# A change to a kernel

A Trainium2 kernel in raw Bass. Each change is traced through the code before it is run; then its result is given, and at the end why.

## The inputs

From the reference program:

~~~python
kernel_name = 'mk_decoder_postln_d1_seqx_r8_faa8b7'
~~~

The reference program's inputs, by name, type and shape:

~~~text
x: float32 [8, 256, 128]
ctx_1024: float32 [8, 256, 128]
L0_attn_ln_w: float32 [128]
L0_attn_ln_b: float32 [128]
L0_attn_W_in: float32 [128, 580]
L0_attn_dt_bias: float32 [4]
L0_attn_A_log: float32 [4]
L0_attn_D: float32 [4]
L0_attn_rms_w: float32 [256]
L0_attn_W_out: float32 [256, 128]
L0_xattn_Wq: float32 [128, 128]
L0_xattn_bq: float32 [128]
L0_xattn_Wk: float32 [128, 128]
L0_xattn_bk: float32 [128]
L0_xattn_Wv: float32 [128, 128]
L0_xattn_bv: float32 [128]
L0_xattn_Wo: float32 [128, 128]
L0_xattn_bo: float32 [128]
L0_ffn_gate_kernel: float32 [128, 8]
L0_ffn_w0: float32 [8, 128, 512]
L0_ffn_w1: float32 [8, 128, 512]
L0_ffn_wo: float32 [8, 512, 128]
~~~

## The kernel

This version passes the check below. Parts that the changes do not touch are left out, as marked.

~~~python
from contextlib import ExitStack
import itertools
import numpy as np
import concourse.bass as bass
from concourse import mybir
F32 = mybir.dt.float32
F32R = mybir.dt.float32r
I32 = mybir.dt.int32
U32 = mybir.dt.uint32
BF16 = mybir.dt.bfloat16
ACT = mybir.ActivationFunctionType
ALU = mybir.AluOpType
AX_X = mybir.AxisListType.X
P = 128
B = 8
S = 256
D = 128
NT = B * S // P
TPS = S // P
# ... lines 20 to 26 left out
AH = 16
HD = D // AH
GJ = 4
GR = AH // GJ
RING = 4
NP = 4
PAIRS_B = AH // 2
NPAIR = PAIRS_B * B
LEAD = 13
NE = 8
FF = 512
FC = FF // P
BANK = 512
TOPK = 2
T = B * S
SLOT_TILES = TOPK * T // P + NE - 1
LT = T // P
PAIRS = T * TOPK
FULL_BATCHES = (5, 7)
FULL_TILES = [-(-(b * S * TOPK - NE * (P - 1)) // P) for b in FULL_BATCHES]
LAST_PART = len(FULL_BATCHES)
PART_BATCHES = (*FULL_BATCHES, B)
TILE_GROUPS = [slice(t, u) for t, u in zip([0, *FULL_TILES], [*FULL_TILES, SLOT_TILES])]
ROW, ROW_CODE, ROW_WEIGHT = D + 2, D, D + 1
EXPERT_ROWS = T + P
SLOT_ROWS = P + NE * EXPERT_ROWS
W_HEAD, W_REST, W_OUT, W_ALL = 0, 2 * FF, 4 * FF, 6 * FF
W_RING = NT * D // FF
PIECES = 3 * NE
XG, AHEAD = 8, 4
LAST_ADDED = SLOT_TILES - 3
XT, TURNED_AHEAD, DOWN_LAG, HS = 3, 2, 3, 3
SCALE = 1.0 / float(np.sqrt(np.float32(HD)))
LEADS_IN = 33
FIRST_TILES, FIRST_PACE, PACE = 7, 3, 4
GROUP = 4
TURNED_SUMS = 2
END_TILES, END_BY_ACT = (0, 2, 6, 10, 14, 16), 12
END_LAST = len(END_TILES) - 2
LAGS = (('load_queries', 12), ('query', 11), ('turn_x1', 10), ('mix_norm', 9), ('mix_residual', 7), ('mix_project', 7), ('turn_mixed', 6))
TILE_LAGS = (('mix_square', 5), ('mix', 3), ('mix_matrix', 0), ('mix_exps', -1), ('scale_inputs', -5), ('mask_decays', -3), ('load_sums', -10))
ALL_MAXIMA = NPAIR - LEAD
# ... lines 69 to 74 stand in the diff
    return [slice(e - w, e) for e, w in zip(ends, widths)], ends[-1]
(IDENT, W_IN, LN_W, LN_B, DT_BIAS), N_FIRST = columns(P, DIN, 1, 1, NH)
(W_K, W_V, B_Q, B_K, B_V), N_KV = columns(D, D, 1, 1, D)
(ROPE_CS, W_O_MIX, A_LOG), N_MIX = columns(2 * TPS * 2 * ROPE, 2 * D, NH)
(CAUSAL, BELOW, ABOVE, EXPERT_OFFSET, W_Q, W_O, B_O, D_SKIP, RMS_W, GATE, MASK, CODES, SPARE, IOTA, ROW_BASE, FULL_BASE), N_REST = columns(
    P, P, P, 1, D, D, D, NH, 2, NE, NE, B * TOPK * TPS, SLOT_TILES, SLOT_TILES, 1, 1)
Y_RING = 6
class Queue:
    def __init__(self, engine):
        self.engine, self.reached = engine, {}
    def wait_ge(self, sem, value):
        if self.reached.get(id(sem), 0) < value:
            self.engine.wait_ge(sem, value)
            self.reached[id(sem)] = value
class Own:
    def __init__(self, queue, sem):
        self.queue, self.sem, self.n = queue, sem, 0
    def step(self, instruction):
        instruction.then_inc(self.sem, 1)
        self.n += 1
    def settle(self):
        self.queue.wait_ge(self.sem, self.n)
class Bank:
    def __init__(self, queue):
        self.queue, self.sem, self.value = queue, None, 0
    def freed_at(self, sem, value):
        self.sem, self.value = sem, value
# ... lines 102 to 107 stand in the diff
    for stage, lag in LAGS:
        for b in range(B):
            if n == tile_step(TPS * b + TPS - 1) + lag:
                yield stage, b
                if stage == "query":
                    yield "load_keys", b
    for stage, lag in TILE_LAGS:
        for t in range(NT):
            if n == tile_step(t) + lag:
                yield stage, t
def after_attention(n):
    for (stage, lag), sooner in zip(AFTER, SOONER):
        for b in range(B):
            if n == PAIRS_B * (b + 1) + 1 + (sooner if b >= SOON_FROM else lag):
                yield from stage(b)
def whole(name):
    return lambda b: ((name, b),)
def half(name, part):
    return lambda b: ((name, b, part),)
READY = ("rank_chosen", "gate_top", "turn_heads", "out_project", "divide")
AFTER = (
    (lambda b: (("rank_chosen", b), ("place_chosen", b)), 15),
    (whole("gate_top"), 9),
    (whole("choose"), 10),
    (whole("split_x2"), 8),
    (whole("x2_norm"), 7),
    (whole("out_project"), 6),
    (whole("turn_heads"), 5),
    (half("divide", 1), 3),
    (half("divide", 0), 2),
    (half("evacuate", 1), 0),
)
SOONER = (10, 9, 9, 7, 6, 5, 4, 3, 2, 0)
SOON_FROM = B - 2
CHOSEN_BY_POOL = 3
COUNTED = PAIRS_B * FULL_BATCHES[0] + 1 + 15
END_HALVES = {
    0: (("silu_table",), ("weigh", NPAIR // 2 - 1, 0), ("split_x2", B - 2)),
    1: (("weigh", NPAIR // 2 - 1, 1), ("evacuate", B - 1, 1)),
# ... lines 147 to 204 left out
def tiles_step(n):
# ... lines 206 to 208 left out
    if n == NPAIR - 4:
        for i in range(AHEAD):
            yield "load_tile", i
    if n == NPAIR - 2:
# ... lines 213 to 215 left out
def middle_order():
    piece = 0
    for n in range(FIRST_STEP, NPAIR):
        quad, odd = divmod(n, 2)
        exps = n if 0 <= n < NPAIR else None
        maxima = n + LEAD if 0 <= n + LEAD < NPAIR else None
        if exps is not None or maxima is not None:
            yield "scores", exps, maxima
        if exps is not None:
            yield "exps", exps
        if maxima is not None:
            yield "maxima", maxima
        for stage, lag in (("split_maxima", SPLIT_LAG), ("maxima_out", ROWS_LAG)):
            b, late = divmod(n + LEAD + 1 - lag, PAIRS_B)
# ... lines 230 to 233 left out
        if 0 <= weighed < NPAIR // 2:
# ... lines 235 to 250 left out
        elif n % PAIRS_B == GR - 1:
# ... lines 252 to 265 left out
SIGNALS = (
# ... lines 267 to 270 left out
    "q_mm max_mm nmax nm_split nm_t nm_out exp_mm probs av_mm av_lo av_hi heads_t o_norm o_t oT wo_mm "
# ... lines 272 to 280 left out
def build(nc, A, out):
    ctx = ExitStack()
    with ctx:
        def sb(name, shape, dt=F32):
            return ctx.enter_context(nc.sbuf_tensor(name, shape, dt))
        psum = ctx.enter_context(nc.psum_tensor("banks", [P, 8, BANK], F32))
        def bank(n, k=1):
# ... lines 288 to 290 left out
        TE, V, C, G = nc.tensor, nc.vector, nc.scalar, nc.gpsimd
# ... lines 292 to 295 left out
        causal, after, before = rest[:, CAUSAL], rest[:, BELOW], rest[:, ABOVE]
# ... lines 297 to 436 left out
        def maxima_of(n):
            return bank(6, 2) if second_slot(n) else MAXIMA
# ... lines 439 to 450 left out
        def tile_ready(i):
            return 3 * sum(i >= n for n in FULL_TILES) + ADDRESSED
# ... lines 453 to 460 left out
        def sync_program():
# ... lines 462 to 469 left out
            load_tiles(x_in, "x", 12, 4, a["rows3"])
            load_tiles(ctx_in, "ctx_1024", 8, 8, a["ctx_g1"])
            SY.dma_start(rest[:, :], A["rest"]).then_inc(a["w_rest"], 16)
            q.wait_ge(s["consts_g"], ZO_SET)
            for i, dram in enumerate((q_dram, k_dram)):
                SY.dma_start(dram.rearrange("b p c q -> p c b q")[:, 3],
                             zo[:, i, :].unsqueeze(1).to_broadcast([P, B, S])).then_inc(a["init_dram"], 16)
            q.wait_ge(s["consts_g"], ZEROS_SET)
            SY.dma_start(slots_dram[0:P, :], zeros[:, :]).then_inc(a["init_dram"], 16)
            def keys_values(b):
                slot = b % 2
                head, rest = (split_qk[:, slot, i, :].bitcast(F32) for i in range(2))
                q.wait_ge(s["split_hi"], b + 1)
                SY.dma_start(k_dram[b, :, 0:3:2, :], head.unsqueeze(1).to_broadcast([P, 2, S])).then_inc(a[f"kw{slot}"], 16)
                q.wait_ge(s["split_lo"], b + 1)
                SY.dma_start(k_dram[b, :, 1, :], rest).then_inc(a[f"kw{slot}"], 16)
            def query(b):
                slot = b % 2
                head, rest = (split_qk[:, slot, i, :].bitcast(F32) for i in range(2))
                q.wait_ge(s["split_hi"], B + b + 1)
                q.wait_ge(s["split_lo"], B + b + 1)
                SY.dma_start(q_dram[b, :, 0:2, :], head.unsqueeze(1).to_broadcast([P, 2, S])).then_inc(a[f"qw{slot}"], 16)
                SY.dma_start(q_dram[b, :, 2, :], rest).then_inc(a[f"qw{slot}"], 16)
            def load_keys(b):
                r = b % RING
                q.wait_ge(a[f"kw{b % 2}"], 32 * (b // 2 + 1))
                q.wait_ge(a["init_dram"], INIT)
                q.wait_ge(s["exp_mm"], PAIRS_B * (b - RING + 1))
                for j in range(GJ):
                    src = k_dram[b, 32 * j:32 * j + 32].rearrange("(r d) c q -> (d c) r q", r=GR)
                    SY.dma_start(keys[32 * j:32 * j + 32, r, :, :].bitcast(F32), src).then_inc(a[f"kr{r}"], 16)
            def load_queries(b):
                r = b % RING
                q.wait_ge(a[f"qw{b % 2}"], 32 * (b // 2 + 1))
                q.wait_ge(a["init_dram"], INIT)
                q.wait_ge(s["exp_mm"], PAIRS_B * (b - RING + 1))
                for j in range(GJ):
                    src = q_dram[b, 32 * j:32 * j + 32].rearrange("(r d) c q -> (d c) r q", r=GR)
                    SY.dma_start(queries[32 * j:32 * j + 32, r, :, :].bitcast(F32), src).then_inc(a[f"qr{r}"], 16)
# ... lines 509 to 515 stand in the diff
                SY.dma_start(cs_dram, cs_rows[:, :]).then_inc(a["cs_out"], 16)
            def load_sums(t):
                if t < TURNED_SUMS:
                    return
                q.wait_ge(a["cs_out"], 16)
                q.wait_ge(s["decay"], t - 3)
                src = cs_dram[NH * t:NH * (t + 1)].rearrange("(o h) l -> o (h l)", o=1).to_broadcast([P, NH * P])
                SY.dma_start(cs_wide[:, t % 4].rearrange("p h l -> p (h l)"), src).then_inc(a[f"cs{t % 4}"], 16)
            def clear_rows(e):
                q.wait_ge(s["steps_v"], 3 * LAST_PART + USED)
                at = SY.value_load(clear_at[0:1, e:e + 1], min_val=0, max_val=SLOT_ROWS - P)
                SY.dma_start(slots_dram[bass.ds(at, P), :], zeros[:, :]).then_inc(a["init_dram"], 16)
            def load_tile(i):
                q.wait_ge(s["steps_v"], tile_ready(i))
                for r in range(2):
                    batches = range(r, PART_BATCHES[sum(i >= n for n in FULL_TILES)], 2)
                    q.wait_ge(a[f"slots{r}"], 16 * len(batches) * TOPK * TPS)
                q.wait_ge(a["init_dram"], INIT + 16 * NE * (i >= FULL_TILES[-1]))
                q.wait_ge(s["exp_mm"], PAIRS_B * (FULL_BATCHES[0] + 1))
                q.wait_ge(s["y_x2"], i - XG + 1)
                at = SY.value_load(tile_at[0:1, 1, i:i + 1], min_val=0, max_val=SLOT_ROWS - P)
                SY.dma_start(xg[:, i % XG, :], slots_dram[bass.ds(at, P), :]).then_inc(a[f"g{i % XG}"], 16)
            def load_weights(n):
                e, i = divmod(n, 3)
                r = n % W_RING
                q.wait_ge(s["x1"], NT)
                q.wait_ge(s["q_mm"], B)
                q.wait_ge(a["qw0"], 32 * B // 2)
                q.wait_ge(a["qw1"], 32 * B // 2)
                q.wait_ge(s["w_lo"], n - W_RING + 1)
                if i < 2:
                    SY.dma_start(w_raw[:, r, :], A[f"L0_ffn_w{i}"][e]).then_inc(a[f"e{r}"], 16)
                else:
                    SY.dma_start(w_raw[:, r, :].rearrange("p (c d) -> p c d", c=FC),
                                 A["L0_ffn_wo"][e].rearrange("(c p) d -> p c d", p=P)).then_inc(a[f"e{r}"], 16)
            stages = dict(keys_values=keys_values, query=query, load_keys=load_keys, load_queries=load_queries,
                          maxima_out=maxima_out, load_weights=load_weights, sums=sums, load_sums=load_sums,
                          clear_rows=clear_rows, load_tile=load_tile)
            for order in (front_order, middle_order):
                for stage, *at in order():
# ... lines 556 to 565 left out
        def tensor_program():
# ... lines 567 to 593 left out
                q.wait_ge(s["split_lo"], b)
                TE.matmul(bank(7)[:, 0:S], wk[:, :], cT[:, slot, :], start=True, stop=True).then_inc(s["kv_mm"], 1)
                for k in range(TPS):
                    m = TE.matmul(bank(6)[:, S + k * P:S + (k + 1) * P], cT[:, slot, k * P:(k + 1) * P], wv[:, :],
                                  start=True, stop=True)
                m.then_inc(s["kv_mm"], 1)
            def turn_bc(g):
                q.wait_ge(s["rot"], GROUP // TPS * (g + 1))
                q.wait_ge(s["proj"], NT)
                q.wait_ge(s["dts"], NT)
                for i in range(2):
                    m = TE.transpose(bank(g)[:, i * P:(i + 1) * P],
                                     rot[:, i, GROUP * g:GROUP * (g + 1), :].rearrange("p t n -> p (t n)"), ident)
                m.then_inc(s["bc_t"], 1)
            def unread(k, n=S):
                q.wait_ge(s["proj"], NT)
                q.wait_ge(s["dts"], NT)
                for _ in range(k):
                    TE.matmul(bank(5)[:, 0:n], ident, w_in[:, 0:n], start=True, stop=True)
            def sums():
                q.wait_ge(s["steps_v"], A_READY)
                q.wait_ge(s["valsb"], NT)
                q.wait_ge(s["split_lo"], B)
                a_flat = a_raw[:, :, :].rearrange("p t h -> p (t h)")
                TE.matmul(bank(6)[0:NT * NH, 0:P], a_flat, causal, start=True, stop=True)
                TE.matmul(bank(7)[:, 0:NT * NH], after, a_flat, start=True, stop=True).then_inc(s["steps_pe"], 1)
                unread(1, P)
                q.wait_ge(s["steps_a"], CS_SET)
                TE.transpose(bank(6)[:, P:P + NT * NH], cs_rows[:, :], ident[0:NT * NH, 0:NT * NH]).then_inc(s["steps_pe"], 1)
                unread(1, P)
                q.wait_ge(s["steps_a"], CS_SET + 2)
                for t in range(TURNED_SUMS):
                    for h in range(NH):
                        m = TE.transpose(sums_turned(t)[:, h * P:(h + 1) * P], cs[:, t, h:h + 1].to_broadcast([P, P]), ident)
                    m.then_inc(s["steps_pe"], 1)
            def unread_step(n):
                if n < 0:
                    q.wait_ge(s["score"], GROUP)
                    for _ in range(1 + (n >= -9)):
# ... lines 633 to 643 stand in the diff
                for _ in range(1 + (n > 4 and n % PAIRS_B < GR)):
                    TE.matmul(AV[:, S:2 * S], ident, kv[:, 0:S], start=True, stop=True)
            def unread_in_mix(width):
                mix_bank.wait()
                TE.matmul(MIX[:, 0:width], ident, kv[:, 0:width], start=True, stop=True)
            def score_tiles():
                q.wait_ge(s["bcT"], NT // GROUP)
                for t in range(NT):
                    at, g = in_group(t)
                    m = TE.matmul(bank(t % GROUP)[:, g * P:(g + 1) * P], bcT[at, g, 0, :], bcT[at, g, 1, :],
                                  start=True, stop=True, tile_position=(at.start, 0))
                m.then_inc(s["score_mm"], 1)
            def mix_matrix(t):
                b, k = divmod(t, TPS)
                if k == 0:
                    at, _ = in_group(t + 1)
                    q.wait_ge(s["steps_a"], DEC_SET)
                    q.wait_ge(s["xdec"], b + 1)
                    mix_bank.wait()
                    TE.matmul(MIX[at, 0:DI], rot[:, 0, t, :], xdec[:, b % 2].rearrange("p h c -> p (h c)"),
                              start=True, stop=True, tile_position=(0, at.start)).then_inc(s["state_mm"], 1)
                    mix_bank.freed_at(s["state"], b + 1)
            def mix(t):
                b, k = divmod(t, TPS)
                r, ring = t % 3, t % 4
                q.wait_ge(s["y_sum"], t)
                q.wait_ge(s["steps_a"], DEC_SET)
                if k == 1:
                    at, g = in_group(t)
                    q.wait_ge(s["state"], b + 1)
                    TE.matmul(Y_SUMS[:, DI:2 * DI], bcT[at, g, 1, :], state[at, :], start=True, stop=True,
                              tile_position=(at.start, 0)).then_inc(s["off_mm"], 1)
                q.wait_ge(s["mat"], t + 1)
                q.wait_ge(s["xdt"], t + 1)
                for h in range(NH):
                    for rows in COLUMN_HALVES:
                        m = TE.matmul(Y_SUMS[rows, h * HP:(h + 1) * HP], decay[:, r, h, rows], xdt[:, ring, h, :],
                                      start=True, stop=True, tile_position=(0, rows.start))
                m.then_inc(s["y_mm"], 1)
# ... lines 683 to 693 left out
                q.wait_ge(s["yT"], b + 1)
                q.wait_ge(s["consts_g"], W_OUT_SET)
                mix_bank.wait()
                for k in range(TPS):
                    for c in range(2):
                        m = TE.matmul(MIX[:, k * D:(k + 1) * D], yT[:, k, c, :], w_out[:, c, :], start=c == 0, stop=c == 1)
                m.then_inc(s["out_mm"], 1)
                mix_bank.freed_at(s["r1"], TPS * (b + 1))
            def turn_x1(b):
                q.wait_ge(s["x1"], TPS * b + 2)
                mix_bank.wait()
                for k in range(TPS):
                    m = TE.transpose(MIX[:, k * P:(k + 1) * P], x1[:, TPS * b + k, :], ident)
                m.then_inc(s["x1_t"], 1)
                mix_bank.freed_at(s["x1T"], b + 1)
            def query(b):
                mix_bank.wait()
                q.wait_ge(s["x1T"], b + 1)
                TE.matmul(MIX[:, S:2 * S], wq[:, :], x1T[:, :], start=True, stop=True).then_inc(s["q_mm"], 1)
                mix_bank.freed_at(s["split_lo"], B + b + 1)
            def maximum(n, k, i):
                b, pr = divmod(n, PAIRS_B)
                ring, (r, half) = b % RING, divmod(pr, 2)
                j = 2 * half + i
                rows_j = slice(32 * j, 32 * j + 32)
                return TE.matmul(maxima_of(n)[:, i * BANK + k * S:i * BANK + (k + 1) * S],
                                 queries[rows_j, ring, r, k * P:(k + 1) * P], keys[rows_j, ring, r, :],
                                 start=True, stop=True, tile_position=(32 * j, 0))
            def exponent(n, k, i):
                b, pr = divmod(n, PAIRS_B)
                ring, (r, half) = b % RING, divmod(pr, 2)
                j = 2 * half + i
                rows_j = slice(32 * j, 32 * j + 32)
                return TE.matmul(EXPS[:, i * BANK + k * S:i * BANK + (k + 1) * S],
                                 keys[rows_j, ring, r, k * P:(k + 1) * P], queries[rows_j, ring, r, :],
                                 start=True, stop=True, tile_position=(32 * j, 0))
            def scores(n, later):
                if later is not None:
                    b = later // PAIRS_B
# ... lines 733 to 739 stand in the diff
                    q.wait_ge(s["score"], GROUP)
                if n is not None:
                    b = n // PAIRS_B
# ... lines 743 to 748 stand in the diff
                            m = exponent(n, k, i)
                            if last:
# ... lines 751 to 757 stand in the diff
                misc.wait()
                for k in range(TPS):
                    m = TE.transpose(MISC[0:2 * AH, k * P:(k + 1) * P],
                                     nm_parts[:, k].rearrange("p j i r -> p (j i r)").bitcast(F32), ident)
                m.then_inc(s["nm_t"], 1)
                misc.freed_at(s["nm_out"], b + 1)
            def weigh(quad, k):
                b, r = divmod(quad, GR)
                if k == 0:
                    q.wait_ge(s["probs"], 2 * quad + 2)
                    q.wait_ge(s["steps_v"], AV_ZERO)
                    q.wait_ge(s["av_lo"], (quad // 2 + 1) // 2)
                    q.wait_ge(s["av_hi"], quad // 2 // 2)
                for j in range(GJ):
                    m = TE.matmul(AV[32 * j:32 * j + HD + 1, r % 2 * S:(r % 2 + 1) * S],
                                  vals[:, TPS * b + k, GR * j + r, :], probs(2 * quad + j // 2)[:, j % 2, k, :],
                                  start=k == 0, stop=k == 1, tile_position=(0, 32 * j))
                if k == 1:
                    m.then_inc(s["av_mm"], 1)
            def divide(b, half):
                q.wait_ge(s["av_lo"], b + 1)
                q.wait_ge(s["av_hi"], b + 1)
                misc.wait()
                for g in range(4):
                    m = TE.transpose(MISC[:, g * P:(g + 1) * P], avT[:, g * S + half * P:g * S + (half + 1) * P], ident)
                m.then_inc(s["heads_t"], 1)
                misc.freed_at(s["o_norm"], TPS * b + half + 1)
            def turn_heads(b):
                q.wait_ge(s["o_norm"], TPS * b + 2)
                misc.wait()
                for k in range(TPS):
                    m = TE.transpose(MISC[:, k * P:(k + 1) * P], o_sb[:, k, :], ident)
                m.then_inc(s["o_t"], 1)
                misc.freed_at(s["oT"], b + 1)
            def out_project(b):
                misc.wait()
                q.wait_ge(a["w_rest"], W_REST_N)
                for k in range(TPS):
                    TE.matmul(MISC[:, k * P:(k + 1) * P], causal[0:1, :], bo[0:1, :], start=True, stop=False)
                    if k == 0:
                        q.wait_ge(s["oT"], b + 1)
                    m = TE.matmul(MISC[:, k * P:(k + 1) * P], oT[:, k * P:(k + 1) * P], wo[:, :], start=False, stop=True)
                m.then_inc(s["wo_mm"], 1)
                misc.freed_at(s["r2"], b + 1)
            def split_x2(b):
                misc.wait()
                if b < B - 2:
                    unread(2)
                q.wait_ge(s["x2"], TPS * b + 2)
                for k in range(TPS):
                    m = TE.transpose(MISC[:, k * P:(k + 1) * P], x2[:, TPS * b + k, :], ident)
                m.then_inc(s["x2_t"], 1)
                misc.freed_at(s["x2T"], b + 1)
            def gate_top(b):
                misc.wait()
                q.wait_ge(s["x2T"], b + 1)
                for k in range(TPS):
                    for rows in COLUMN_HALVES:
                        m = TE.matmul(MISC[rows, k * NE:(k + 1) * NE], x2T[:, k * P + rows.start:k * P + rows.stop], gate[:, :],
                                      start=True, stop=True, tile_position=(0, rows.start))
                m.then_inc(s["gate_mm"], 1)
                misc.freed_at(s["logit"], b + 1)
            def rank_chosen(b):
                q.wait_ge(s["chosen"], b + 1)
                q.wait_ge(s["consts_g"], ROUTE_CONSTS)
                misc.wait()
                for t in range(TPS):
                    for u in range(t):
                        TE.matmul(MISC[:, t * NE:(t + 1) * NE], ones_b[:, :], chosen[:, u, :], start=u == 0, stop=False)
                    TE.matmul(MISC[:, t * NE:(t + 1) * NE], before_b[:, :], chosen[:, t, :], start=t == 0, stop=True)
                for t in range(TPS):
                    m = TE.matmul(MISC[:, TPS * NE:(TPS + 1) * NE], ones_b[:, :], chosen[:, t, :],
                                  start=t == 0, stop=t == TPS - 1)
                m.then_inc(s["rank_mm"], 1)
                misc.freed_at(s["counted"], b + 1)
            def rank_tiles(part):
# ... lines 834 to 840 stand in the diff
                if part:
                    misc.freed_at(s["steps_v"], 3 * part + SELECTED)
            def place_tiles(part):
                at, tiles_of = tile_sums(part)[1], TILE_GROUPS[part]
                q.wait_ge(s["steps_v"], 3 * part + SELECTED)
                if part:
                    misc.wait()
                    misc.freed_at(s["steps_v"], 3 * part + ADDRESSED)
                TE.matmul(at[:, 0, :], rest[:, EXPERT_OFFSET], to_slots[:, tiles_of], start=True, stop=True)
# ... lines 850 to 856 stand in the diff
            expert_at = {}
            def expert_of(i):
                q.wait_ge(s["steps_v"], tile_ready(i))
                expert_at[i] = TE.value_load(tile_at[0:1, 0, i:i + 1], min_val=0, max_val=(NE - 1) * W_ALL)
            def up(i):
                q.wait_ge(s["xT_hi"], i + 1)
                q.wait_ge(s["xT_lo"], i + 1)
                q.wait_ge(s["hid"], i - 1)
                q.wait_ge(s["w_lo"], PIECES)
                if i == 1:
                    q.wait_ge(s["probs"], NPAIR)
                for n, (xh, c) in enumerate(((0, W_HEAD), (0, W_REST), (1, W_HEAD))):
                    for j in range(2):
                        m = TE.matmul(up_bank(i, j), xT[:, i % XT, xh, :],
                                      all_weights[:, c + j * FF:][:, bass.ds(expert_at[i], FF)], start=n == 0, stop=n == 2)
                    if n == 1 and i + 1 < SLOT_TILES:
                        expert_of(i + 1)
                m.then_inc(s["up_mm"], 1)
            def turn_hidden(i):
                slot = i % 2
                q.wait_ge(s["hid"], i + 1)
                q.wait_ge(s["av_lo"], B)
                q.wait_ge(s["av_hi"], B)
                q.wait_ge(s["hsT_lo"], i if i < TURNED_ALONE else i - 1)
                if i == TURNED_ALONE:
                    misc.wait()
                for c in range(FC):
                    m = TE.transpose(hidden_bank(i)[:, c * P:(c + 1) * P], hid[:, slot, c * P:(c + 1) * P], ident)
                m.then_inc(s["turn_mm"], 1)
            def down(i):
                slot = i % HS
                yb, _ = shared(i)
                q.wait_ge(s["hsT_hi"], i + 1)
                q.wait_ge(s["hsT_lo"], i + 1)
                q.wait_ge(s["xT_lo"], min(i + 2 * TURNED_AHEAD + 1, SLOT_TILES))
                q.wait_ge(s["y_add"], i - 1)
                for c in range(FC):
                    w = all_weights[:, W_OUT + 2 * c * D:][:, bass.ds(expert_at[i], 2 * D)]
                    TE.matmul(yb[:, 0:2 * D], hsT[:, slot, 0, c * P:(c + 1) * P], w, start=c == 0, stop=False)
# ... lines 896 to 912 left out
        def vector_program():
# ... lines 914 to 999 left out
                    q.wait_ge(s["off_mm"], b + 1)
                    q.wait_ge(s["steps_a"], DEC_SET)
                    own.step(V.tensor_tensor(
                        yoff[:, :].rearrange("p (h c) -> p h c", h=NH), Y_SUMS[:, DI:2 * DI].rearrange("p (h c) -> p h c", h=NH),
                        ecs[:, t, :].unsqueeze(2).to_broadcast([P, NH, HP]), ALU.mult))
                    own.settle()
                    q.wait_ge(s["skip"], t + 1)
                    own.step(V.tensor_tensor(yoff[:, :], yoff[:, :], add, ALU.add))
                    own.settle()
                    add = yoff[:, :]
                q.wait_ge(s["skip"], t + 1)
                q.wait_ge(s["yT_t"], b - 1)
                q.wait_ge(s["sq"], TPS * (b - 1))
                V.tensor_tensor(y[:, bb, k, :], Y_SUMS[:, 0:DI], add, ALU.add).then_inc(s["y_sum"], 1)
            def mix_residual(b):
                bb = b % 2
                q.wait_ge(s["rms"], b + 1)
                q.wait_ge(s["out_mm"], b + 1)
                q.wait_ge(s["x1"], TPS * (b - 1))
                for k in range(TPS):
                    V.scalar_tensor_tensor(r1[:, bb, k, :], MIX[:, k * D:(k + 1) * D], rms[:, bb, k:k + 1],
                                           x_in[:, TPS * b + k, :], ALU.mult, ALU.add).then_inc(s["r1"], 1)
                q.wait_ge(s["r1"], TPS * (b + 1))
                for k in range(TPS):
                    own.step(V.bn_stats(st1[:, k, :], r1[:, bb, k, :]))
                own.settle()
                for k in range(TPS):
                    V.bn_aggr(mv1[:, bb, k, :], st1[:, k, :]).then_inc(s["ln1_var"], 1)
            def mix_norm(b):
                bb = b % 2
                q.wait_ge(s["ln1"], b + 1)
                for k in range(TPS):
                    V.tensor_scalar(x1[:, TPS * b + k, :], r1[:, bb, k, :], mv1[:, bb, k, 0:1], rs1[:, bb, k:k + 1],
                                    ALU.subtract, ALU.mult).then_inc(s["x1"], 1)
            def query(b):
                slot = b % 2
                q.wait_ge(s["split_hi"], B + b + 1)
                V.scalar_tensor_tensor(split_qk[:, slot, 1, :], MIX[:, S:2 * S], kv[:, B_Q],
                                       split_qk[:, slot, 0, :].bitcast(F32), ALU.add, ALU.subtract).then_inc(s["split_lo"], 1)
            def maxima(n):
# ... lines 1040 to 1049 stand in the diff
                    q.wait_ge(s["heads_t"], TPS * b)
                    q.wait_ge(a["init_dram"], INIT)
                    V.tensor_copy(avT[:, BANK:], AV).then_inc(s["av_hi"], 1)
            def divide(b, half):
                av = MISC.rearrange("p (r j c) -> p r j c", r=GR, c=32)
                q.wait_ge(s["heads_t"], TPS * b + half + 1)
                q.wait_ge(s["o_norm"], TPS * b + half)
                own.step(V.reciprocal(rec[:, :].rearrange("p (r j) -> p r j", r=GR), av[:, :, :, HD]))
                own.settle()
                q.wait_ge(s["o_t"], b)
                V.tensor_tensor(o_sb[:, half, :].rearrange("p (j r d) -> p r j d", r=GR, d=HD), av[:, :, :, 0:HD],
                                rec[:, :].rearrange("p (r j) -> p r j", r=GR).unsqueeze(3).to_broadcast([P, GR, GJ, HD]),
                                ALU.mult).then_inc(s["o_norm"], 1)
            def out_project(b):
                q.wait_ge(s["wo_mm"], b + 1)
                q.wait_ge(s["x1"], TPS * (b + 1))
                q.wait_ge(s["x2"], TPS * b)
                V.tensor_tensor(r2, MISC[:, 0:S].rearrange("p (k d) -> p k d", k=TPS), x1[:, TPS * b:TPS * b + TPS, :],
                                ALU.add).then_inc(s["r2"], 1)
                q.wait_ge(s["r2"], b + 1)
                for k in range(TPS):
                    own.step(V.bn_stats(st2[:, k, :], r2[:, k, :]))
                own.settle()
                for k in range(TPS):
                    V.bn_aggr(mv2[:, k, :], st2[:, k, :]).then_inc(s["ln2_var"], 1)
            def x2_norm(b):
                q.wait_ge(s["ln2"], b + 1)
                q.wait_ge(s["r1"], TPS * (b + 1))
                for k in range(TPS):
                    V.tensor_scalar(x2[:, TPS * b + k, :], r2[:, k, :], mv2[:, k, 0:1], rs2[:, k:k + 1],
                                    ALU.subtract, ALU.mult).then_inc(s["x2"], 1)
            def gate_top(b):
                q.wait_ge(s["gate_mm"], b + 1)
                V.tensor_copy(logit[:, :, :].rearrange("p t e -> p (t e)"), MISC[:, 0:TPS * NE]).then_inc(s["logit"], 1)
                q.wait_ge(s["logit"], b + 1)
                q.wait_ge(s["ge"], 2 * b - 1)
                for k in range(TPS):
                    own.step(V.max(top[:, k, :], logit[:, k, :]))
                own.settle()
                for k in range(TPS):
# ... lines 1090 to 1100 left out
            def rank_chosen(b):
# ... lines 1102 to 1120 left out
                q.wait_ge(a[f"slots{b % 2}"], 16 * TOPK * TPS * (b // 2))
                own.step(V.tensor_reduce(places, picked[:, :, :, :].rearrange("p k t e -> p (k t) e"), AX_X, ALU.add))
# ... lines 1123 to 1130 left out
            def count_tiles(part):
# ... lines 1132 to 1140 left out
                own.step(V.tensor_reduce(rows_of[:, :], of_row[:, :], AX_X, ALU.add))
# ... lines 1142 to 1146 left out
            def rank_tiles(part):
# ... lines 1148 to 1155 left out
                if part < LAST_PART:
                    q.wait_ge(s["steps_v"], 3 * part + SELECTED)
                    own.step(V.tensor_reduce(in_full[:, :], to_slots[:, 0:tiles_of.stop], AX_X, ALU.add))
# ... lines 1159 to 1224 left out
        def scalar_program():
# ... lines 1226 to 1332 left out
            def split_x2(b):
# ... lines 1334 to 1337 left out
                q.wait_ge(a[f"slots{b % 2}"], 16 * TOPK * TPS * (b // 2))
# ... lines 1339 to 1392 left out
        def pool_program():
# ... lines 1394 to 1415 left out
            def scale_inputs(t):
                b, k = divmod(t, TPS)
                r = t % 4
                xs = proj[:, t, DI:2 * DI].rearrange("p (h c) -> p h c", h=NH)
                q.wait_ge(s["steps_v"], DT_READY)
                q.wait_ge(s["y_mm"], t - 3)
                q.wait_ge(s["xdec"], (t - 4) // TPS + 1)
                G.tensor_tensor(xdt[:, r], xs, dts[:, t, :].unsqueeze(2).to_broadcast([P, NH, HP]), ALU.mult).then_inc(s["xdt"], 1)
                q.wait_ge(s["y_sum"], t - 3)
                G.tensor_tensor(skip[:, r], xs, d_skip[:, :].unsqueeze(2).to_broadcast([P, NH, HP]), ALU.mult).then_inc(s["skip"], 1)
                if k == 0:
                    q.wait_ge(s["xdt"], t + 1)
                    q.wait_ge(s["steps_a"], DEC_SET)
                    q.wait_ge(s["state_mm"], b - 1)
                    G.tensor_tensor(xdec[:, b % 2], xdt[:, r],
                                    dec[:, t, :].unsqueeze(2).to_broadcast([P, NH, HP]), ALU.mult).then_inc(s["xdec"], 1)
            def mix(t):
                b, k = divmod(t, TPS)
                q.wait_ge(s["y_sum"], t + 1)
                G.tensor_tensor(y[:, b % 2, k, :], y[:, b % 2, k, :], proj[:, t, 0:DI], ALU.mult).then_inc(s["y_gated"], 1)
            def turn_mixed(b):
                bb = b % 2
                q.wait_ge(s["sq"], TPS * (b + 1))
                G.tensor_scalar(ss[:, bb, :], ss[:, bb, :], 1.0, DI * 1e-6, ALU.mult, ALU.add).then_inc(s["rms_in"], 1)
                q.wait_ge(s["rms_in"], b + 1)
                q.wait_ge(s["r1"], TPS * (b - 1))
                G.tensor_tensor(rms[:, bb, :], ss[:, bb, :], minus_half[:, 0:TPS], ALU.pow).then_inc(s["rms"], 1)
            def mix_residual(b):
                bb = b % 2
                q.wait_ge(s["ln1_var"], TPS * (b + 1))
                G.tensor_scalar(mv1[:, bb, :, 1], mv1[:, bb, :, 1], 1.0, 0.25 * 1e-5, ALU.mult, ALU.add).then_inc(s["ln1_in"], 1)
                q.wait_ge(s["ln1_in"], b + 1)
                q.wait_ge(s["x1"], TPS * (b - 1))
                G.tensor_tensor(rs1[:, bb, :], mv1[:, bb, :, 1], minus_half[:, 0:TPS], ALU.pow).then_inc(s["ln1"], 1)
            def out_project(b):
                q.wait_ge(s["ln2_var"], TPS * (b + 1))
                G.tensor_scalar(mv2[:, :, 1], mv2[:, :, 1], 1.0, 1e-5, ALU.mult, ALU.add).then_inc(s["ln2_in"], 1)
                q.wait_ge(s["ln2_in"], b + 1)
                q.wait_ge(s["x2"], TPS * b)
# ... lines 1455 to 1461 stand in the diff
                G.tensor_tensor(nm_parts[:, :, :, 1, :], raw, nm_parts[:, :, :, 0, :].bitcast(F32), ALU.subtract).then_inc(s["nm_split"], 1)
            def choose(b):
                q.wait_ge(s["topped"], TPS * (b + 1))
                q.wait_ge(s["counted"], b)
                q.wait_ge(s["consts_g"], E_SET)
                G.tensor_tensor(gap[:, :], top[:, :, 1], top[:, :, 0], ALU.subtract).then_inc(s["ge"], 1)
                q.wait_ge(s["ge"], 2 * b + 1)
                G.tensor_tensor(gap_e[:, :], base_e[:, :], gap[:, :], ALU.pow).then_inc(s["ge"], 1)
                if b >= CHOSEN_BY_POOL:
                    return
                q.wait_ge(a["w_rest"], W_REST_N)
                for i in range(TOPK * TPS):
                    k, t = divmod(i, TPS)
                    own.step(G.tensor_scalar(choice[:, k, t], iota[:, 0:NE], topi[:, t, k:k + 1], None, ALU.is_equal))
                own.settle()
                G.tensor_tensor(chosen[:, :, :], choice[:, 0], choice[:, 1], ALU.add).then_inc(s["chosen"], 1)
            def place_chosen(b):
                q.wait_ge(s["counted"], b + 1)
                q.wait_ge(s["rows_x2"], b + 1)
                for i in range(TOPK * TPS):
                    G.indirect_dma_start(slots_dram[:, :], bass.IndirectOffsetOnAxis(ap=place_u[:, b % 2, i:i + 1], axis=0),
                                         rows[:, b % 2, i // TPS, i % TPS, :], None).then_inc(a[f"slots{b % 2}"], 16)
            def split_weights(n):
                e, i = divmod(n, 3)
                raw = w_raw[:, n % W_RING, :]
                if i < 2:
                    head, rest = (w_split[:, e, c + i * FF:c + (i + 1) * FF] for c in (W_HEAD, W_REST))
                else:
                    raw = raw.rearrange("p (c d) -> p c d", c=FC)
                    head, rest = (w_split[:, e, W_OUT:].rearrange("p (c h d) -> p c h d", c=FC, h=2)[:, :, h, :] for h in range(2))
                q.wait_ge(s["w_hi"], n + 1)
                G.tensor_tensor(rest, raw, head.bitcast(F32), ALU.subtract).then_inc(s["w_lo"], 1)
            def down(i):
                y = y_slot[:, i % Y_RING, :]
                if i < LAST_ADDED:
                    q.wait_ge(s["y_add"], i + 1)
                    G.tensor_tensor(y, y, xg[:, i % XG, 0:D], ALU.add).then_inc(s["y_x2"], 1)
                    q.wait_ge(s["y_x2"], i + 1)
                else:
# ... lines 1501 to 1589 left out
~~~

## The check

Each version is built for the chip and then run in the instruction-level simulator with its race detector on. The run must end, and the outputs must be finite and agree with the reference within bounds. A version can fail by a data race, a semaphore race, a deadlock, NaN or inf, wrong values, a read of memory that it has not written, or a refusal by the build. The simulator fills memory that was never written with NaN and refuses most reads of bytes that still belong to an earlier tile. The race detector takes semaphore waits and drains, with what follows from them, as order. Queue order serves between TensorE's matmuls and transposes, except in the row-tile case below; on another engine it does not order a compute instruction's write after an earlier compute instruction's read, whatever the distance. It also counts as data races, when nothing orders them, two engines on one PSUM bank and 32-partition quadrant, reads included; two matmuls from different row tiles of one tiling mode into one bank and quadrant; and two Pool instructions in which different Q7 cores both read or both write the same 16 partitions, the cores being counted from each operand's start partition. A wait on an engine's compute instruction covers its earlier compute instructions. Most reads of SBUF or PSUM bytes last written under another tensor's name are refused, padding included.

## Change 1, to the kernel above

~~~diff
--- before.py
+++ after.py
@@ -69,6 +69,7 @@
 FIRST_STEP, UNREAD_FROM = -LEADS_IN - 10, -LEADS_IN
 SPLIT_LAG, ROWS_LAG = 0, 3
 UNREAD_IN_MIX = {1: S, 4: S, 5: P, 8: 3 * P, 9: S, 13: 3 * P, 16: 3 * P, 17: 3 * P, 21: S, 24: 3 * P}
+HALVED = frozenset((15, 16, 19, 20, 23, 24, 27, 28, 35, 36, 43, 44))
 COLUMN_HALVES = (slice(0, P // 2), slice(P // 2, P))
 def columns(*widths):
     ends = list(itertools.accumulate(widths))
@@ -102,6 +103,8 @@
     def wait(self):
         if self.sem is not None:
             self.queue.wait_ge(self.sem, self.value)
+def reductions(n):
+    return n + sum(m < n for m in HALVED)
 def tile_step(t):
     return FIRST_PACE * min(t, FIRST_TILES) + PACE * max(t - FIRST_TILES, 0) - LEADS_IN
 def mixer_step(n):
@@ -509,7 +512,7 @@
             def maxima_out(b):
                 r = b % RING
                 q.wait_ge(s["nm_out"], b + 1)
-                q.wait_ge(s["nmax"], PAIRS_B * (b + 1))
+                q.wait_ge(s["nmax"], reductions(PAIRS_B * (b + 1)))
                 SY.dma_start(queries[3:P:16, r, :, :].bitcast(F32), nm_rows[:, :].bitcast(F32)).then_inc(a[f"mr{r}"], 16)
             def sums():
                 q.wait_ge(s["steps_a"], CS_SET)
@@ -633,11 +636,11 @@
                         TE.matmul(EXPS[:, 0:S], ident, kv[:, 0:S], start=True, stop=True)
                     return
                 if n in (ALL_MAXIMA - 1, ALL_MAXIMA):
-                    q.wait_ge(s["nmax"], NPAIR - 1)
+                    q.wait_ge(s["nmax"], reductions(NPAIR - 1))
                     TE.matmul(MIX[:, 0:S], ident, kv[:, 0:S], start=True, stop=True)
                     return
                 if n > ALL_MAXIMA:
-                    q.wait_ge(s["nmax"], NPAIR)
+                    q.wait_ge(s["nmax"], reductions(NPAIR))
                     TE.matmul(MAXIMA[:, BANK:BANK + S], ident, kv[:, 0:S], start=True, stop=True)
                     return
                 q.wait_ge(s["steps_v"], AV_ZERO)
@@ -733,7 +736,8 @@
                     q.wait_ge(a[f"qr{b % RING}"], 64 * (b // RING + 1))
                     q.wait_ge(a[f"kr{b % RING}"], 64 * (b // RING + 1))
                     slots = 2 if later - LEAD > LAST_MIXER else 1
-                    q.wait_ge(s["nmax"], later - slots + 1)
+                    freed = later - slots
+                    q.wait_ge(s["nmax"], reductions(freed) + 1 if freed in HALVED else reductions(freed + 1))
                     if second_slot(later):
                         q.wait_ge(s["y_sum"], NT)
                         mix_bank.wait()
@@ -743,6 +747,8 @@
                     q.wait_ge(a[f"mr{b % RING}"], MAX_ROWS * (b // RING + 1))
                     q.wait_ge(s["probs"], n)
                 for k in range(TPS):
+                    if later is not None and k:
+                        q.wait_ge(s["nmax"], reductions(freed + 1))
                     for i in range(2):
                         last = k == TPS - 1 and i == 1
                         if n is not None:
@@ -751,7 +757,7 @@
                                 m.then_inc(s["exp_mm"], 1)
                         if later is not None:
                             m = maximum(later, k, i)
-                            if last:
+                            if last or later in HALVED and i == 1:
                                 m.then_inc(s["max_mm"], 1)
             def maxima_out(b):
                 q.wait_ge(s["nm_split"], 2 * (b + 1))
@@ -834,7 +840,7 @@
                 q.wait_ge(s["steps_v"], 3 * part + USED)
                 q.wait_ge(s["consts_g"], ROUTE_CONSTS)
                 if part == 0:
-                    q.wait_ge(s["nmax"], NPAIR)
+                    q.wait_ge(s["nmax"], reductions(NPAIR))
                 else:
                     misc.wait()
                 TE.matmul(tile_sums(part)[0], before_b[:, :], used_b[:, :], start=True, stop=True).then_inc(s["steps_pe"], 1)
@@ -850,7 +856,7 @@
                 TE.matmul(at[:, 1, :], rest[:, ROW_BASE], to_slots[:, tiles_of], start=True, stop=True).then_inc(s["steps_pe"], 1)
             def turn_x2(i):
                 q.wait_ge(a[f"g{i % XG}"], 16 * (i // XG + 1))
-                q.wait_ge(s["nmax"], NPAIR)
+                q.wait_ge(s["nmax"], reductions(NPAIR))
                 q.wait_ge(s["xT_lo"], i - 1)
                 q.wait_ge(s["y_add"], i - 2 * TURNED_AHEAD - 1)
                 TE.transpose(shared(i)[1], xg[:, i % XG, 0:D], ident).then_inc(s["xg_t"], 1)
@@ -1040,10 +1046,15 @@
                 b, pr = divmod(n, PAIRS_B)
                 r, half = divmod(pr, 2)
                 most = nm[:, b % 2].rearrange("p k (j r) -> p j k r", r=GR)[:, 2 * half:2 * half + 2, :, r]
-                q.wait_ge(s["max_mm"], n + 1)
                 q.wait_ge(s["nm_split"], 2 * (b - 1))
-                V.tensor_reduce(most, maxima_of(n).rearrange("p (j k q) -> p j k q", j=2, k=TPS), AX_X, ALU.max,
-                                negate=True).then_inc(s["nmax"], 1)
+                columns = maxima_of(n).rearrange("p (j k q) -> p j k q", j=2, k=TPS)
+                if n in HALVED:
+                    for k in range(TPS):
+                        q.wait_ge(s["max_mm"], reductions(n) + k + 1)
+                        V.tensor_reduce(most[:, :, k], columns[:, :, k], AX_X, ALU.max, negate=True).then_inc(s["nmax"], 1)
+                else:
+                    q.wait_ge(s["max_mm"], reductions(n + 1))
+                    V.tensor_reduce(most, columns, AX_X, ALU.max, negate=True).then_inc(s["nmax"], 1)
             def evacuate(b, half):
                 if half:
                     q.wait_ge(s["av_mm"], GR * (b + 1))
@@ -1455,7 +1466,7 @@
                 G.tensor_tensor(rs2[:, :], mv2[:, :, 1], minus_half[:, 0:TPS], ALU.pow).then_inc(s["ln2"], 1)
             def split_maxima(b):
                 raw = nm[:, b % 2].rearrange("p k (j r) -> p k j r", r=GR)
-                q.wait_ge(s["nmax"], PAIRS_B * (b + 1))
+                q.wait_ge(s["nmax"], reductions(PAIRS_B * (b + 1)))
                 q.wait_ge(s["nm_t"], b)
                 G.tensor_copy(nm_parts[:, :, :, 0, :], raw).then_inc(s["nm_split"], 1)
                 q.wait_ge(s["nm_split"], 2 * b + 1)
~~~

### Trace

1. Hunks, in order.
 - `HALVED` adds twelve pair numbers, 15 to 44.
 - `reductions(n)` is n plus the count of halved pairs below n.
 - The sync `maxima_out` wait on `nmax` is rescaled.
 - The `unread_step` waits on `nmax` are rescaled.
 - In `scores`, the wait before the maxima matmuls becomes `reductions(freed) + 1` if `freed` is halved. A second wait is added at k = 1, and `max_mm` gets an extra increment after (k = 0, i = 1) for a halved `later`.
 - The waits in `rank_tiles` and `turn_x2` are rescaled.
 - Vector `maxima` does two reduces, one per k, for a halved pair. They read the `maxima_of(n)` banks, write `nm` and increment `nmax`.
 - The Pool `split_maxima` wait is rescaled.

2. Counts of `reductions`. None of 0..14 is halved, so `reductions(15)` = 15. Then `reductions(16)` = 17, `reductions(17)` = 19 and `reductions(19)` = 21. All twelve lie below 64 (NPAIR = 8 * 8), so `reductions(NPAIR)` = 76 and `reductions(NPAIR - 1)` = 75. The Vector engine raises `nmax` once per whole pair and twice per halved pair, so its total after pair n is `reductions(n + 1)`. The `maxima_out` and `split_maxima` waits for batch 1 ask for `reductions(16)` = 17, which is the total after pair 15. These rescaled waits keep their old meaning.

3. Counts of `max_mm`. The condition `if last or later in HALVED and i == 1` parses as last or (halved and i == 1). A halved pair therefore increments at (0,1) and at (1,1), two in all, and a whole pair only at (1,1). Pair 15 raises it 15 -> 16 -> 17. The reduces wait for `reductions(15) + 0 + 1` = 16 and then 17. Pair 14 waits for `reductions(15)` = 15. The numbers agree.

4. Name `freed`: could it be read unset? It is assigned under `if later is not None:` and read at k = 1 under `later is not None and k`. For later = 0 with one slot it is -1, which is not in HALVED, and `reductions(0)` = 0, so no wait is issued. That holds.

5. Could the k = 1 wait deadlock? For later = 16 it asks for `reductions(16)` = 17, produced by the second reduce of pair 15. That reduce needs `max_mm` 17, issued by the previous `scores`. Nothing in pair 16 is needed for it. On the printed lines there is no cycle.

6. Shapes of the halved reduce. `most` is p, j(2), k(2) after r is fixed, so `most[:, :, k]` is [P, 2]. `columns[:, :, k]` is [P, 2, 256]. Reducing over X gives [P, 2]. There is one PSUM input and the output goes to `nm` in SBUF, which is legal for the Vector engine. Together the two halves write the same four elements as before, and the wait on `nm_split` still stands before both.

7. Which banks does each half touch? `maximum` writes `maxima_of(n)[:, i * BANK + k * S:i * BANK + (k + 1) * S]` with BANK = 512 and S = 256. A bank is 2 KiB, or 512 fp32.
 - i = 0, k = 0: first bank, columns 0..255.
 - i = 1, k = 0: second bank, columns 0..255.
 - i = 0, k = 1: first bank, columns 256..511.
 - i = 1, k = 1: second bank, columns 256..511.
 So i picks the bank and k picks a half inside it. All outputs span 128 partitions, hence all four quadrants. The reduce for one k reads that half of both banks. The split by k does not separate banks.

8. Question: for one halved pair, does anything keep the k = 1 matmuls apart from the k = 0 reduce? Take later = 15, with one slot if 15 - 13 = 2 does not exceed `LAST_MIXER` (its value is not printed).
 - TensorE waits for `nmax` >= `reductions(15)` = 15, as `freed` = 14 is not halved.
 - It issues (0,0) and then (0,1), which raises `max_mm` to 16.
 - At k = 1 it waits for `nmax` >= `reductions(15)` = 15, already met.
 - It issues (1,0) and (1,1) into columns 256..511 of both banks.
 - The Vector engine, at `max_mm` >= 16, starts the k = 0 reduce, reading columns 0..255 of the same two banks. It raises `nmax` to 16 on completion.
 No wait of TensorE for `nmax` 16 stands between the (0,1) and (1,0) matmuls, and the reduce waits only for (0,1), not for (1,1). The exponent matmuls in between wait for nothing further at k = 1. The read and the writes are unordered in the same bank and all four quadrants. With two slots `freed` would be 13 and the wait would be smaller still, so the finding does not depend on the slot count.

9. Are disjoint columns enough? The Trainium skill's PSUM page says that a TensorE write and a VectorE read in one bank and quadrant collide even at disjoint columns, and that PSUM must be guarded by bank × quadrant rather than by address. The check counts this as a data race. The suspicion stays open as a real fault.

10. The second overlap, across pairs. Take later = 16, `freed` = 15, which is halved. The first wait is `reductions(15) + 1` = 16, met once the first reduce of pair 15 ends. TensorE then writes (0,0) and (0,1) of pair 16 into columns 0..255. The second reduce of pair 15 (which leads to `nmax` 17) may be reading columns 256..511 of the same banks. The wait for 17 comes only at k = 1, after those matmuls. This is a second collision of the same sort, given one slot with both pairs in `MAXIMA`. The removed wait was `later - slots + 1` = 16 under the old counting, i.e. the whole of pair 15, and it had ordered them.

11. Row tiles among the matmuls: i = 0 and i = 1 use different row tiles (32 * j) but different banks. k = 0 and k = 1 for the same i share a row tile, so queue order serves. For unhalved pairs the waits cover the whole pair.

12. The rescaled waits in `rank_tiles` and `turn_x2`, at 76, equal the final count. `nmax` has one incrementing engine, so no semaphore race appears in the printed lines. Values would agree in plain arithmetic, since each half is read after its matmul and overwritten only after its reduce.

13. Weighing: the builder has no visible objection, the counts close and no deadlock is seen. The collision in step 8 is unordered on every schedule for every halved pair, first at pair 15, and step 10 adds another. The forecast is a PSUM bank conflict between TensorE writes of `maximum(15, 1, i)` and the Vector reduce of half 0, reported as a data race.

Verdict before the run: it fails with a data race (chance of passing: 4 in 100).

### Result

The version failed with a data race.

~~~text
PsumBankConflict: PSUM bank conflict (core 0): DVE READ(banks) and the earlier PE WRITE(banks) both use PSUM bank 2, partitions 0-31, and nothing orders them: the earlier instruction is PE instruction #386 and engine DVE is only synchronized with PE instructions through #384.
Prior Instruction I-1609 :  PE Matmult out=[dt.float32@banks_set+1280:[[4096, 128], [1, 256]]] in=[dt.float32r@scores_in_set+526080:[[8192, 32], [1, 256]], dt.float32r@scores_in_set+530304:[[8192, 32], [1, 128]]] start_tensor_calc=True stop_tensor_calc=True tile_size=(32, 128) tile_position=(64, 0) 
Current Instruction I-6512 : DVE TensorReduce wait:S[s_max_mm]>=16 out=[dt.float32@nm_set+43:[[64, 128], [4, 2]]] in=[dt.float32@banks_set+1024:[[4096, 128], [512, 2], [1, 256]]] op=AluOpType.max axis=AxisListType.X negate=True  update:S[s_nmax]++1
~~~

## Trying a fix

Step 8 found this. In bank 2, PE #386 is `maximum(15, 1, 0)` at +1280, row 64; the DVE reduce at +1024 waits for `max_mm` 16, ordering PE only through #384. Halves are therefore made banks in both matmul order and reduces; ordering every pair so also mends step 10.

~~~diff
--- before.py
+++ after.py
@@ -757,5 +757,5 @@
                                 m.then_inc(s["exp_mm"], 1)
                         if later is not None:
-                            m = maximum(later, k, i)
+                            m = maximum(later, i, k)
                             if last or later in HALVED and i == 1:
                                 m.then_inc(s["max_mm"], 1)
@@ -1050,7 +1050,7 @@
                 columns = maxima_of(n).rearrange("p (j k q) -> p j k q", j=2, k=TPS)
                 if n in HALVED:
-                    for k in range(TPS):
-                        q.wait_ge(s["max_mm"], reductions(n) + k + 1)
-                        V.tensor_reduce(most[:, :, k], columns[:, :, k], AX_X, ALU.max, negate=True).then_inc(s["nmax"], 1)
+                    for i in range(2):
+                        q.wait_ge(s["max_mm"], reductions(n) + i + 1)
+                        V.tensor_reduce(most[:, i], columns[:, i], AX_X, ALU.max, negate=True).then_inc(s["nmax"], 1)
                 else:
                     q.wait_ge(s["max_mm"], reductions(n + 1))
~~~

Each first half now fills and reads one bank, while the second half uses the other. The first `nmax` wait frees the first bank, and the k = 1 wait frees the second, for whole and halved pairs alike. Counts, `[P, 2]` outputs and exponent order stay unchanged. Each maxima bank still gets one row tile per pair, and the waits order the next pair's different tile. The remaining risk is a hidden user of the second slot or an ordering in left-out lines. Chance of passing: 91 in 100.

The patched version passed the check.

The patched version passed in the simulator and was not run on a chip. It cures the fault: in each halved pair the matmuls of the first half and their reduce keep to one bank, and the other half has its own. It adds no wait and keeps all twelve halved pairs, giving up only the split by `k`. Its `maximum(later, i, k)` also reorders whole pairs, which step 10's overlap needs; no run tested that part alone.

## Why change 1 failed

The rule is in the check and on the Trainium skill's PSUM page: two engines may not be in one bank and quadrant unordered, even at disjoint columns. Before the change, `max_mm` rose only after a pair's last matmul, and the `later - slots + 1` wait held the next user of the banks until the whole reduce was done. On a chip, an overlap raises `PSUM_COLLISION` and can give wrong reads.

The trace in hindsight. The forecast before the first run was right, and by the true cause. Step 8 decided it, with step 7's finding that `i` picks the bank.

Step 11 is too loose: "For unhalved pairs the waits cover the whole pair". That holds where the freed pair is unhalved, but not before the k = 0 matmuls of an unhalved pair whose freed pair is halved. Pair 17 with one slot, or 18 with two, has `freed` = 16 and first waits for 17 + 1 = 18, while pair 16 ends at 19. The step also looks for row tiles only inside one pair. With one slot, pair 16 starts in row tiles 0 and 32 once `nmax` is 16. Nothing then orders its (0,1) matmul, in row tile 32, after the (1,1) matmul of pair 15, which uses row tile 96 in the same bank. The check counts that as a data race too, since queue order does not serve across row tiles of one tiling mode in one bank and quadrant. No run showed it, and the patched version orders these matmuls through the reduce of each bank.

Step 10's collision is real by the code for one slot, but no run showed it. The patched version lacks it, since the k = 0 matmuls write only the bank that the first reduce has freed. Steps 8 and 10 touch the unprinted `LAST_MIXER`, but step 8 does not depend on it. The patched version keeps the k = 1 wait and runs to its end, which agrees with step 5.

To carry over. When a PSUM handoff between two engines is split into parts, map each part's indices to banks and quadrants. Check that no access of one engine can run beside an access of the other in the same bank and quadrant, both within one tile and against the next user of the banks. Check likewise matmuls from different row tiles.
